# A change to a kernel

A Trainium2 kernel in raw Bass. Each change is traced through the code before it is run; then its result is given, and at the end why.

## The inputs

The reference program's inputs, by name, type and shape:

~~~text
x: float32 [16, 128, 160]
ctx_2048: float32 [16, 128, 256]
fside_S_0: float32 [128]
L0_xattn_W_q: float32 [160, 160]
L0_xattn_W_k: float32 [256, 160]
L0_xattn_W_v: float32 [256, 160]
L0_xattn_W_k_ip: float32 [256, 160]
L0_xattn_W_v_ip: float32 [256, 160]
L0_xattn_W_out: float32 [160, 160]
L0_xattn_b_out: float32 [160]
~~~

## The kernel

This version passes the check below. Parts that the changes do not touch are left out, as marked.

~~~python
from contextlib import ExitStack
import concourse.bass as bass
from concourse import mybir
F32 = mybir.dt.float32
F32R = mybir.dt.float32r
ALU = mybir.AluOpType
ACT = mybir.ActivationFunctionType
AX_X = mybir.AxisListType.X
B, S, C = 16, 128, 160
H, D = 20, 8
T, NIP, E = 124, 4, 256
TOK = T + NIP
EC = E // 128
CH = C // 2
CR = CH + 1
WIN = NIP + TOK
ROWS = 4 * D
HG = 4
G = H // HG
# ... lines 20 to 32 stand in the diff
        def sem(name):
            return ctx.enter_context(nc.semaphore(name))
        def two(make, name, *a):
            return [make(f"{name}{p}", *a) for p in range(2)]
        wq_sb = sb("wq_sb", [CH, 2, C])
        wq_scaled = sb("wq_scaled", [CH, 2, C])
        wk_sb = sb("wk_sb", [128, EC, C])
        wv_sb = sb("wv_sb", [128, EC, C])
        wkip_sb = sb("wkip_sb", [128, EC, C])
        wvip_sb = sb("wvip_sb", [128, EC, C])
# ... lines 43 to 48 stand in the diff
        ip_ss = sb("ip_ss", [B * NIP, 3])
        ipunit = sb("ipunit", [B * NIP, E])
        ipunitT = sb("ipunitT", [128, EC, B * NIP])
        kip_split = sb("kip_split", [CH, 2, 2, B * NIP], F32R)
        vip_sb = sb("vip_sb", [B * NIP, C])
        xT_sb = two(sb, "xT_sb", [CH, 2, S])
        xn_sb = two(sb, "xn_sb", [S, C])
# ... lines 56 to 61 left out
        main_rhs = two(sb, "main_rhs", [TOK, NPAIR, RW])
        negmax = two(sb, "negmax", [S, H])
        probs = two(sb, "probs", [S, H, T])
        probsT = two(sb, "probsT", [T, HG, S])
        norm2 = two(sb, "norm2", [S, H])
        small = two(sb, "small", [S, NPAIR, SMALL])
        ip_score = two(sb, "ip_score", [S, H, NIP])
        junk = sb("junk", [S, 2 * PG, T])
        one = sb("one", [128, 1])
        exponent = sb("exponent", [S, H])
        guard = sb("guard", [S, H])
        clamped = sb("clamped", [S, H])
        rnorm = sb("rnorm", [S, H])
        rden = sb("rden", [S, H])
        ip_stage = sb("ip_stage", [S, H, NIP])
        fused = sb("fused", [S, H, NIP])
        centred = sb("centred", [S, H, NIP])
        ip_exp_half = sb("ip_exp_half", [S, H, 2])
        ipmax = sb("ipmax", [S, H])
# ... lines 81 to 84 left out
        ip_probs = sb("ip_probs", [S, H, NIP])
        text = two(sb, "text", [S, C])
        vrep = two(sb, "vrep", [S, NIP, H, D])
# ... lines 88 to 92 left out
        out_sb = two(sb, "out_sb", [S, C])
        def bank(name):
            return ctx.enter_context(nc.psum_tensor(name, [128, BANK], F32))
        score_ps = two(bank, "score_ps")
        probsT_ps = two(bank, "probsT_ps")
        main_ps = two(bank, "main_ps")
        pa = bank("pa")
        pb = bank("pb")
# ... lines 101 to 107 left out
        s_wvip_in = sem("s_wvip_in")
        s_const_in = sem("s_const_in")
        s_vip_out = sem("s_vip_out")
        s_ctx_in = two(sem, "s_ctx_in")
        s_xT_in = two(sem, "s_xT_in")
        s_xn_in = two(sem, "s_xn_in")
        s_vrep_in = two(sem, "s_vrep_in")
        s_kst = sem("s_kst")
        s_qst = sem("s_qst")
        s_kd = two(sem, "s_kd")
# ... lines 118 to 123 stand in the diff
        s_iprn = sem("s_iprn")
        s_ipunit = sem("s_ipunit")
        s_ipunit_T = sem("s_ipunit_T")
        s_ipunitT = sem("s_ipunitT")
# ... lines 128 to 131 left out
        s_vip = sem("s_vip")
# ... lines 133 to 136 left out
        s_transp = sem("s_transp")
        s_main = sem("s_main")
# ... lines 139 to 143 left out
        s_exp = sem("s_exp")
        s_probsT = sem("s_probsT")
# ... lines 146 to 149 left out
        s_norm = sem("s_norm")
        s_stats = sem("s_stats")
        s_ipmax = sem("s_ipmax")
        s_rip = sem("s_rip")
        s_attn = sem("s_attn")
        s_oT = sem("s_oT")
        s_final = sem("s_final")
        s_ipcol = sem("s_ipcol")
        s_vcopy = sem("s_vcopy")
        s_rnorm = sem("s_rnorm")
        s_ipstage = sem("s_ipstage")
        s_fuse = sem("s_fuse")
        s_centred = sem("s_centred")
        s_ipsum = sem("s_ipsum")
        s_ipprobs = sem("s_ipprobs")
        s_text = sem("s_text")
        s_ipout = sem("s_ipout")
        block = ctx.enter_context(nc.Block())
        def windows(eng, window):
            for w in range(4):
                window(w, w % 2, w // 2, w)
# ... lines 171 to 177 stand in the diff
        def has_group(w, g, lag):
            return w is None or 0 <= G * w + g - lag < G * B
        def wait(eng, s, value):
            if isinstance(value, int) and value <= 0:
                return
            eng.wait_ge(s, value)
        def ip_output(eng, b, p, i):
            n = 1 - p
            wait(eng, s_vrep_in[n], 16 * (i - 1 + p))
            wait(eng, s_ipprobs, 2 * (b - 2))
            wait(eng, s_ipout, 3 * (b - 3))
            eng.tensor_tensor(ip_prod[:, :, :, :], vrep[n][:, :, :, :],
                               ip_probs[:, :, :].rearrange("s h m -> s m h").unsqueeze(3).broadcast_to([S, NIP, H, D]),
                               ALU.mult).then_inc(s_ipout, 1)
            r = ip_prod[:, :, :, :].rearrange("s m h d -> s m (h d)")
            wait(eng, s_ipout, 3 * (b - 3) + 1)
            eng.tensor_tensor(ip_half[:, :, :], r[:, 0:2, :], r[:, 2:4, :], ALU.add).then_inc(s_ipout, 1)
            wait(eng, s_ipout, 3 * (b - 3) + 2)
            wait(eng, s_attn, b - 3)
            eng.tensor_tensor(ip_out[:, :], ip_half[:, 0, :], ip_half[:, 1, :], ALU.add).then_inc(s_ipout, 1)
        def store_k(eng, n):
            for x in range(2):
                src = kq_split[:, x, :, :].rearrange("p a t -> p (a t)").bitcast(F32)
# ... lines 201 to 217 left out
        def _(sp):
# ... lines 219 to 227 left out
            sp.dma_start(ctxT_sb[1][:, :, NIP:TOK], ctxT[1]).then_inc(s_ctx_in[1], 16)
            sp.dma_start(xT_sb[1][:, :, :], xT[1]).then_inc(s_xT_in[1], 16)
            sp.wait_ge(s_zeros[0], 1)
            sp.wait_ge(s_kst, 32)
            load_k(sp, 0)
            sp.wait_ge(s_gstage, 1)
            sp.dma_start(main_rhs[0][:, :, D + 1:D + 1 + WIN],
# ... lines 235 to 241 stand in the diff
                if w == 1:
                    sp.wait_ge(s_vip, 1)
                    sp.dma_start(vip_d, vip_sb[:, :]).then_inc(s_vip_out, 16)
                if has(w) and has(w, ahead=1):
# ... lines 246 to 248 left out
                if has(w) and has(w, ahead=2):
                    wait(sp, s_gv_mm, b + 1)
                    sp.dma_start(ctxT_sb[p][:, :, NIP:TOK], ctxT[b + 2]).then_inc(s_ctx_in[p], 16)
                    sp.dma_start(xT_sb[p][:, :, :], xT[b + 2]).then_inc(s_xT_in[p], 16)
                if has(w) and has(w, ahead=1):
# ... lines 254 to 256 left out
                    load_q(sp, n)
                if has(w, lag=2):
                    if w == 2:
# ... lines 260 to 269 stand in the diff
                    sp.dma_start(main_rhs[n][:, :, D + 1:D + 1 + WIN],
                                 g_stage[:, :].unsqueeze(1).broadcast_to([TOK, NPAIR, WIN])).then_inc(s_grep[n], 16)
                if has(w, lag=3):
# ... lines 273 to 280 stand in the diff
            pool.memset(exponent[:, :], -0.5).then_inc(s_fill, 1)
            pool.memset(k_diag[1][:, :, :, :].bitcast(F32), 0.0).then_inc(s_zeros[1], 1)
# ... lines 283 to 288 stand in the diff
                src = ipunitT[:, :, bass.ds(b * NIP, NIP)].unsqueeze(2).broadcast_to([128, EC, 2, NIP])
                pool.tensor_copy(cols, src).then_inc(s_ipcol, 1)
            def k_columns(b):
                pool.tensor_copy(kq_split[:, 0:2, :, T:TOK].bitcast(F32),
                                 kip_split[:, :, :, bass.ds(b * NIP, NIP)].bitcast(F32)).then_inc(s_kcol, 1)
# ... lines 294 to 302 left out
            def v_columns(n, vst, mains):
                wait(pool, s_vstage, vst)
                wait(pool, s_main, mains)
                r = main_rhs[n]
                vs = v_stage[:, :].rearrange("t (r a d) -> t r a d", a=2, d=D)
                ones = one[0:T, 0:1].unsqueeze(2).broadcast_to([T, NPAIR, D])
# ... lines 309 to 314 stand in the diff
                n = 1 - p
# ... lines 316 to 328 stand in the diff
                    pool.tensor_tensor(text[p][:, :].rearrange("s (r a d) -> s r a d", a=2, d=D), v_sum,
                                       per_head(rden, D), ALU.mult).then_inc(s_text, 1)
                if has(w, lag=1):
                    wait(pool, s_max, G * b)
                    wait(pool, s_fuse, 2 * (b - 1))
                    pool.tensor_tensor(ip_stage[:, :, :], ip_score[n][:, :, :],
                                       one[:, 0:1].unsqueeze(2).broadcast_to([S, H, NIP]), ALU.mult).then_inc(s_ipstage, 1)
# ... lines 336 to 341 left out
                if has(w, lag=2):
                    wait(pool, s_ipmax, b - 1)
                    pool.tensor_tensor(centred[:, :, :], fused[:, :, :],
                                       ipmax[:, :].unsqueeze(2).broadcast_to([S, H, NIP]), ALU.subtract).then_inc(s_centred, 1)
                if has(w, lag=2):
                    wait(pool, s_ipexp, b - 1)
                    pool.tensor_tensor(ip_exp_half[:, :, :], ip_exp[:, :, 0:2], ip_exp[:, :, 2:4], ALU.add).then_inc(s_ipsum, 1)
                    wait(pool, s_ipsum, 2 * (b - 2) + 1)
# ... lines 350 to 362 stand in the diff
                    wait(pool, s_ipprobs, 2 * (b - 2) + 1)
                    wait(pool, s_ipout, 3 * (b - 3) + 1)
# ... lines 365 to 374 stand in the diff
            act.dma_start(wq_sb[:, :, :], wq).then_inc(s_wq_in, 16)
            act.wait_ge(s_wq_in, 16)
            act.activation(wq_scaled[:, :, :], wq_sb[:, :, :], ACT.Copy, scale=SCALE).then_inc(s_wq, 1)
            act.wait_ge(s_kq_mm, 1)
            act.activation(kq_split[:, 0:2, 0, 0:T], pb[0:CH, 0:2 * TOK].rearrange("p (x t) -> p x t", t=TOK)[:, :, 0:T],
                           ACT.Copy).then_inc(s_hi, 1)
# ... lines 381 to 388 left out
            def v_stages():
                act.activation(v_stage[:, :], pa[0:T, WIN:WIN + C], ACT.Copy).then_inc(s_vstage, 1)
            act.wait_ge(s_lo, 2)
            store_q(act, 0)
            act.wait_ge(s_fill, 2)
            act.wait_ge(s_gv_mm, 1)
            gv_stage()
# ... lines 396 to 405 stand in the diff
                        wait(act, s_qst, 64 * (b + 1))
                        act.activation(kq_split[:, :, 0, :], pb[0:CH, :].rearrange("p (x t) -> p x t", x=4),
                                       ACT.Copy).then_inc(s_hi, 1)
                    if g == 2 and has(w) and has(w, ahead=1):
                        wait(act, s_gv_mm, b + 2)
                        wait(act, s_grep[p], 16 * (i + 1))
                        gv_stage()
# ... lines 413 to 424 stand in the diff
                        act.activation(ip_exp[:, :, :], centred[:, :, :], ACT.Exp).then_inc(s_ipexp, 1)
                    if has(w):
                        act.wait_ge(s_max, grp + 1)
                        for j in range(HG):
                            h = HG * g + j
                            last = act.activation(probs[p][:, h, :], score_ps[(p * G + g) % 2][:, j * TOK:j * TOK + T],
# ... lines 431 to 436 stand in the diff
            dve.wait_ge(s_ipn_in, 16)
            dve.tensor_tensor_reduce(ip_junk[:, :], ip_sb[:, :], ip_sb[:, :], 1.0, 0.0, ALU.mult, ALU.add,
                                     ip_ss[:, 0:1]).then_inc(s_ipnorm, 1)
            dve.wait_ge(s_ipnorm, 1)
            dve.tensor_scalar(ip_ss[:, 1:2], ip_ss[:, 0:1], EPS2, None, ALU.max).then_inc(s_ipnorm, 1)
            dve.wait_ge(s_hi, 1)
            dve.tensor_tensor(kq_split[:, 0:2, 1, 0:T], pb[0:CH, 0:2 * TOK].rearrange("p (x t) -> p x t", t=TOK)[:, :, 0:T],
                              kq_split[:, 0:2, 0, 0:T], ALU.subtract).then_inc(s_lo, 1)
            dve.wait_ge(s_kiphi, 1)
            dve.tensor_tensor(kip_split[:, :, 1, :], probsT_ps[0][0:CH, 0:2 * B * NIP].rearrange("p (x t) -> p x t", x=2),
                              kip_split[:, :, 0, :], ALU.subtract).then_inc(s_kip, 1)
            dve.wait_ge(s_iprn, 1)
            dve.tensor_scalar(ipunit[:, :], ip_sb[:, :], ip_ss[:, 2:3], 0.5, ALU.mult, ALU.mult).then_inc(s_ipunit, 1)
            dve.wait_ge(s_hi, 2)
            dve.tensor_tensor(kq_split[:, 2:4, 1, :], score_ps[1][0:CH, 0:2 * S].rearrange("p (x t) -> p x t", x=2),
                              kq_split[:, 2:4, 0, :], ALU.subtract).then_inc(s_lo, 1)
# ... lines 453 to 481 stand in the diff
                        dve.tensor_tensor(attn_out[:, :], ip_out[:, :], text[n][:, :], ALU.add).then_inc(s_attn, 1)
                    if g == 4 and has(w, lag=2):
                        wait(dve, s_ipsum, 2 * (b - 1))
# ... lines 485 to 494 stand in the diff
                        wait(dve, s_store[n], 16 * (i - 2 + p))
                        dve.tensor_tensor(out_sb[n][:, :], pa[:, 0:C], xn_sb[n][:, :], ALU.add).then_inc(s_final, 1)
                    if g == 0 and has(w) and has(w, ahead=1):
                        wait(dve, s_hi, b + 3)
# ... lines 499 to 519 stand in the diff
                    if g == 3 and has(w, lag=3):
                        wait(dve, s_oT_tr, b - 2)
                        wait(dve, s_final_mm, b - 3)
                        dve.tensor_copy(oT[0:CH, :, :].rearrange("c a s -> c (a s)"), pa[0:CH, 0:2 * S]).then_inc(s_oT, 1)
                    if has(w):
                        wait(dve, s_scores, grp + 1)
                        if g == 0:
                            wait(dve, s_ipstage, b - 1)
                        sc = score_ps[(p * G + g) % 2][:, :].rearrange("s (h t) -> s h t", t=TOK)
                        dve.tensor_copy(ip_score[p][:, HG * g:HG * g + HG, :], sc[:, :, T:TOK])
                        dve.tensor_reduce(negmax[p][:, HG * g:HG * g + HG], sc[:, :, 0:T], AX_X, ALU.max,
                                          negate=True).then_inc(s_max, 1)
                    if g == 2 and w == 0:
# ... lines 533 to 538 stand in the diff
                for x in range(2):
                    for c in range(EC):
                        mm = pe.matmul(bank[0:CH, x * TOK:x * TOK + width], wk_sb[:, c, x * CH:(x + 1) * CH],
                                       ctxT_sb[n][:, c, NIP:NIP + width], start=(c == 0), stop=(c == EC - 1))
                return mm
            def project_q(bank, lo, n):
                for x in range(2):
                    for c in range(2):
                        mm = pe.matmul(bank[0:CH, lo + x * S:lo + (x + 1) * S], wq_scaled[:, c, x * CH:(x + 1) * CH],
                                       xT_sb[n][:, c, :], start=(c == 0), stop=(c == 1))
                return mm
            def gram_and_v(n):
                for lo, width, r in ((0, WIN, ctxT_sb[n]), (WIN, C, wv_sb)):
                    for c in range(EC):
                        mm = pe.matmul(pa[0:T, lo:lo + width], ctxT_sb[n][:, c, NIP:TOK], r[:, c, :],
# ... lines 554 to 560 left out
            for x in range(2):
                for c in range(EC):
                    mm = pe.matmul(probsT_ps[0][0:CH, x * B * NIP:(x + 1) * B * NIP], wkip_sb[:, c, x * CH:(x + 1) * CH],
# ... lines 564 to 567 left out
            project_q(score_ps[1], 0, 0).then_inc(s_kq_mm, 1)
            pe.wait_ge(s_ident_in, 16)
            pe.wait_ge(s_ipunit, 1)
            for c in range(EC):
                mm = pe.transpose(main_ps[1][:, c * B * NIP:(c + 1) * B * NIP], ipunit[:, c * 128:(c + 1) * 128],
                                  ident_sb[0:B * NIP, 0:B * NIP])
            mm.then_inc(s_ipunit_T, 1)
# ... lines 575 to 580 stand in the diff
            pe.wait_ge(s_lo, 2)
# ... lines 582 to 587 stand in the diff
                    grp = b * G + g
                    if g == 3 and has(w, lag=3):
                        wait(pe, s_attn, b - 2)
                        if has(w, ahead=1):
                            wait(pe, s_vstage, b + 2)
                        wait(pe, s_final, b - 3)
                        for c in range(2):
                            mm = pe.transpose(pa[0:CH, c * S:(c + 1) * S], attn_out[:, c * CH:(c + 1) * CH], ident_sb[:, :])
                        mm.then_inc(s_oT_tr, 1)
                    if has(w):
# ... lines 598 to 600 left out
                        wait(pe, s_exp, grp - 1)
                        pe.matmul(score_ps[(p * G + g) % 2][:, :], q_stack[p][:, g, :],
# ... lines 603 to 646 stand in the diff
                        wait(pe, s_ipcol, b + 3)
                        wait(pe, s_lo, b + 3)
                        project_k(pb, p, TOK)
                        project_q(pb, 2 * TOK, p).then_inc(s_kq_mm, 1)
                    if g == 1 and has(w) and has(w, ahead=1):
                        wait(pe, s_final, b - 3)
# ... lines 653 to 658 stand in the diff
    import concourse.bacc as bacc
    from concourse.bass_utils import run_bass_kernel_spmd
    def chunks(a, n):
        return np.ascontiguousarray(np.moveaxis(a.reshape(n, a.shape[0] // n, *a.shape[1:]), 0, 1))
    x = np.asarray(x)
    cx = np.asarray(ctx_2048)
    wk, wv, wkip, wvip = (np.asarray(a) for a in (L0_xattn_W_k, L0_xattn_W_v, L0_xattn_W_k_ip, L0_xattn_W_v_ip))
    wv_swapped = wv.reshape(E, NPAIR, 2, D)[:, :, ::-1].reshape(E, C)
    wout = np.asarray(L0_xattn_W_out)
# ... lines 668 to 671 left out
    arrays = {
# ... lines 673 to 676 left out
        "ipn": ip,
        "smask": np.ascontiguousarray(np.asarray(fside_S_0).reshape(S, 1)),
        "wq": chunks(np.asarray(L0_xattn_W_q), 2),
        "wk": chunks(wk, EC),
        "wv": chunks(wv_swapped, EC),
        "wkip": chunks(wkip, EC),
# ... lines 683 to 688 stand in the diff
            for name, a in arrays.items()}
    k_d = nc.dram_tensor("k_d", (2, C, 2, 2 * TOK), F32, kind="Internal").ap()
    q_d = nc.dram_tensor("q_d", (2, C, 2, 2 * S), F32, kind="Internal").ap()
    vip_d = nc.dram_tensor("vip_d", (B * NIP, C), F32, kind="Internal").ap()
    out = nc.dram_tensor("out", (B, S, C), F32, kind="ExternalOutput").ap()
    xattn_program(nc, **args, k_d=k_d, q_d=q_d, vip_d=vip_d, out=out)
    r = run_bass_kernel_spmd(nc, [arrays], core_ids=[0])
    return r.results[0]["out"]
~~~

## The check

Each version is built for the chip and then run in the instruction-level simulator with its race detector on. The run must end, and the outputs must be finite and agree with the reference within bounds. A version can fail by a data race, a semaphore race, a deadlock, NaN or inf, wrong values, a read of memory that it has not written, or a refusal by the build. The simulator fills memory that was never written with NaN and refuses most reads of bytes that still belong to an earlier tile. The race detector takes semaphore waits and drains, with what follows from them, as order. Queue order serves between TensorE's matmuls and transposes, except in the row-tile case below; on another engine it does not order a compute instruction's write after an earlier compute instruction's read, whatever the distance. It also counts as data races, when nothing orders them, two engines on one PSUM bank and 32-partition quadrant, reads included; two matmuls from different row tiles of one tiling mode into one bank and quadrant; and two Pool instructions in which different Q7 cores both read or both write the same 16 partitions, the cores being counted from each operand's start partition. A wait on an engine's compute instruction covers its earlier compute instructions. Most reads of SBUF or PSUM bytes last written under another tensor's name are refused, padding included.

## Change 1, to the kernel above

~~~diff
--- before.py
+++ after.py
@@ -20,13 +20,15 @@
 PG = HG // 2
 NPAIR = H // 2
 PARTED = 3
+TAIL = 3
+LAST = B - TAIL
 SCALE = float(D) ** -0.5
 EPS2 = 1e-24
 MAIN = D + 1 + NIP + T
 SMALL = 2 * (D + 1 + NIP)
 RW = SMALL + T
 BANK = 512
-def xattn_program(nc, xT, xn, ctxT, ipT, ipn, smask, wq, wk, wv, wkip, wvip, wout, ident, k_d, q_d, vip_d, out):
+def xattn_program(nc, xT, xn, ctxT, ipT, ipn, smask, wq, wk, wv, wkip, wvip, wout, ident, hmask, k_d, q_d, vip_d, out):
     with ExitStack() as ctx:
         def sb(name, shape, dt=F32):
             return ctx.enter_context(nc.sbuf_tensor(name, shape, dt))
@@ -43,6 +45,25 @@
         wout_sb = sb("wout_sb", [CR, 2, C])
         ident_sb = sb("ident_sb", [128, 128])
         smask_sb = sb("smask_sb", [S, 1])
+        hmask_sb = sb("hmask_sb", [CH, 2, H])
+        vipT_sb = sb("vipT_sb", [CH, 2, TAIL, NIP])
+        vspread = sb("vspread", [CH, TAIL, 2, H * NIP])
+        vw_sb = sb("vw_sb", [CH, TAIL, C])
+        tailT = [sb(f"tailT{k}", [CR, 3, S]) for k in range(TAIL)]
+        tail_rden = sb("tail_rden", [S, H])
+        tail_guard = sb("tail_guard", [S, H])
+        tail_clamped = sb("tail_clamped", [S, H])
+        tail_rnorm = sb("tail_rnorm", [S, H])
+        tail_text = sb("tail_text", [S, C])
+        tail_fused = sb("tail_fused", [S, H, NIP])
+        tail_centred = two(sb, "tail_centred", [S, H, NIP])
+        tail_exp = two(sb, "tail_exp", [S, H, NIP])
+        tail_max = sb("tail_max", [S, H])
+        tail_sum = sb("tail_sum", [S, H])
+        tail_rip = sb("tail_rip", [S, H])
+        tail_probs = two(sb, "tail_probs", [S, H, NIP])
+        tail_xn = sb("tail_xn", [S, C])
+        tail_out = sb("tail_out", [S, C])
         ipT_sb = sb("ipT_sb", [128, EC, B * NIP])
         ip_sb = sb("ip_sb", [B * NIP, E])
         ip_junk = sb("ip_junk", [B * NIP, E])
@@ -118,6 +139,25 @@
         s_qd = two(sem, "s_qd")
         s_grep = two(sem, "s_grep")
         s_store = two(sem, "s_store")
+        s_hmask_in = sem("s_hmask_in")
+        s_wout_in = sem("s_wout_in")
+        s_tail_xn_in = sem("s_tail_xn_in")
+        s_tail_store = sem("s_tail_store")
+        s_vipT_mm = sem("s_vipT_mm")
+        s_vipT = sem("s_vipT")
+        s_vspread = sem("s_vspread")
+        s_vw_mm = sem("s_vw_mm")
+        s_vw = sem("s_vw")
+        s_tail_tr = sem("s_tail_tr")
+        s_tail_T = sem("s_tail_T")
+        s_tail_mm = sem("s_tail_mm")
+        s_tail_stats = sem("s_tail_stats")
+        s_tail_rnorm = sem("s_tail_rnorm")
+        s_tail_text = sem("s_tail_text")
+        s_tail_chain = sem("s_tail_chain")
+        s_tail_centred = sem("s_tail_centred")
+        s_tail_exp = sem("s_tail_exp")
+        s_tail_probs = sem("s_tail_probs")
         s_fill = sem("s_fill")
         s_zeros = two(sem, "s_zeros")
         s_ipnorm = sem("s_ipnorm")
@@ -171,7 +211,7 @@
             with eng.Fori(2, B // 2 - 1) as i:
                 for p in range(2):
                     window(i * 2 + p, p, i, None)
-            for w in range(B - 2, B + 3):
+            for w in range(B - 2, B):
                 window(w, w % 2, w // 2, w)
         def has(w, lag=0, ahead=0):
             return w is None or 0 <= w - lag + ahead < B
@@ -235,7 +275,6 @@
                          g_stage[:, :].unsqueeze(1).broadcast_to([TOK, NPAIR, WIN])).then_inc(s_grep[0], 16)
             sp.dma_start(wvip_sb[:, :, :], wvip).then_inc(s_wvip_in, 16)
             sp.dma_start(smask_sb[:, :], smask).then_inc(s_const_in, 16)
-            sp.dma_start(wout_sb[:, :, :], wout).then_inc(s_const_in, 16)
             sp.wait_ge(s_zeros[1], 1)
             def window(b, p, i, w):
                 n = 1 - p
@@ -260,10 +299,11 @@
                         sp.wait_ge(s_vip_out, 16)
                     wait(sp, s_final, b - 3)
                     sp.dma_start(xn_sb[p][:, :], xn[b - 2]).then_inc(s_xn_in[p], 16)
-                    wait(sp, s_ipout, 3 * (b - 4) + 1)
-                    sp.dma_start(vrep[p][:, :, :, :].rearrange("s m h d -> s (m h d)"),
-                                 bass.AP(vip_d.tensor, vip_d.offset + (b - 2) * (NIP * C),
-                                         [[0, S], [1, NIP * C]])).then_inc(s_vrep_in[p], 16)
+                    if w is None or w - 2 < LAST:
+                        wait(sp, s_ipout, 3 * (b - 4) + 1)
+                        sp.dma_start(vrep[p][:, :, :, :].rearrange("s m h d -> s (m h d)"),
+                                     bass.AP(vip_d.tensor, vip_d.offset + (b - 2) * (NIP * C),
+                                             [[0, S], [1, NIP * C]])).then_inc(s_vrep_in[p], 16)
                 if has(w) and has(w, ahead=1):
                     wait(sp, s_main, NPAIR * b)
                     wait(sp, s_gstage, b + 2)
@@ -273,8 +313,18 @@
                     wait(sp, s_final, b - 2)
                     sp.dma_start(out[b - 3], out_sb[n][:, :]).then_inc(s_store[n], 16)
             windows(sp, window)
-            for p in range(2):
-                sp.wait_ge(s_store[p], 16 * (B // 2))
+            sp.dma_start(tail_xn[:, :], xn[B - 1]).then_inc(s_tail_xn_in, 16)
+            sp.wait_ge(s_final, LAST)
+            sp.dma_start(xn_sb[0][:, :], xn[B - 2]).then_inc(s_xn_in[0], 16)
+            sp.wait_ge(s_final, LAST + 1)
+            sp.dma_start(out[LAST], out_sb[1][:, :]).then_inc(s_store[1], 16)
+            sp.wait_ge(s_final, LAST + 2)
+            sp.dma_start(out[LAST + 1], out_sb[0][:, :]).then_inc(s_store[0], 16)
+            sp.wait_ge(s_final, LAST + 3)
+            sp.dma_start(out[LAST + 2], tail_out[:, :]).then_inc(s_tail_store, 16)
+            sp.wait_ge(s_store[0], 16 * (B // 2))
+            sp.wait_ge(s_store[1], 16 * (B // 2 - 1))
+            sp.wait_ge(s_tail_store, 16)
         @block.gpsimd
         def _(pool):
             pool.memset(one[:, :], 1.0)
@@ -283,6 +333,8 @@
             pool.memset(g_stage[:, :], 0.0)
             for n in range(2):
                 pool.memset(bass.AP(main_rhs[n], D, [[NPAIR * RW, TOK], [RW, NPAIR], [RW - 2 * D - 1, 2]]), 1.0)
+            for k in range(TAIL):
+                pool.memset(tailT[k][:, :, :], 1.0)
             pool.memset(oT[:, :, :], 1.0).then_inc(s_fill, 1)
             def ip_columns(b, p):
                 cols = bass.AP(ctxT_sb[p], 0, [[EC * WIN, 128], [WIN, EC], [TOK, 2], [1, NIP]])
@@ -309,6 +361,13 @@
                 pool.tensor_tensor(r[0:T, :, 0:D], vs[:, :, 0, :], ones, ALU.mult)
                 pool.tensor_tensor(r[0:T, :, RW - D:RW], vs[:, :, 1, :], ones, ALU.mult).then_inc(s_vcopy, 1)
             v_columns(0, 1, 0)
+            pool.wait_ge(s_hmask_in, 16)
+            pool.wait_ge(s_vipT, 1)
+            for k in range(TAIL):
+                pool.tensor_tensor(vspread[:, k, :, :].rearrange("p x (h m) -> p x h m", m=NIP),
+                                   vipT_sb[:, :, k, :].unsqueeze(2).broadcast_to([CH, 2, H, NIP]),
+                                   hmask_sb[:, :, :].unsqueeze(3).broadcast_to([CH, 2, H, NIP]),
+                                   ALU.mult).then_inc(s_vspread, 1)
             def per_head(t, width):
                 return t[:, :].rearrange("s (r a) -> s r a", a=2).unsqueeze(3).broadcast_to([S, NPAIR, 2, width])
             def window(b, p, i, w):
@@ -316,13 +375,13 @@
                 num = bass.AP(small[p], 0, [[NPAIR * SMALL, S], [SMALL, NPAIR], [SMALL - NIP, 2], [1, NIP]])
                 v_sum = bass.AP(small[p], NIP + 1, [[NPAIR * SMALL, S], [SMALL, NPAIR], [D, 2], [1, D]])
                 if has(w, lag=2):
-                    wait(pool, s_rnorm, b if w == B + 1 else b - 1)
+                    wait(pool, s_rnorm, b - 1)
                     pool.tensor_tensor(fused[:, :, :].rearrange("s (r a) m -> s r a m", a=2), num,
                                        per_head(rnorm, NIP), ALU.mult).then_inc(s_fuse, 1)
                     wait(pool, s_fuse, 2 * (b - 2) + 1)
                     wait(pool, s_ipstage, b - 1)
                     pool.tensor_tensor(fused[:, :, :], fused[:, :, :], ip_stage[:, :, :], ALU.add).then_inc(s_fuse, 1)
-                if has(w, lag=3) and (w is None or w < B):
+                if has(w, lag=3):
                     ip_output(pool, b, p, i)
                 if has(w, lag=2):
                     wait(pool, s_attn, b - 3)
@@ -350,13 +409,9 @@
                     pool.tensor_tensor(ipsum[:, :], ip_exp_half[:, :, 0], ip_exp_half[:, :, 1], ALU.add).then_inc(s_ipsum, 1)
                 if has(w, ahead=1):
                     v_columns(n, b + 2, NPAIR * b)
-                if w == B:
-                    heads = slice(0, HG * PARTED)
-                    wait(pool, s_stats, 3 * b)
-                    pool.tensor_tensor(rnorm[:, heads], clamped[:, heads], exponent[:, heads], ALU.pow).then_inc(s_rnorm, 1)
                 if has(w, lag=2):
                     if w == 2:
-                        pool.wait_ge(s_const_in, 16 * 2)
+                        pool.wait_ge(s_const_in, 16)
                     wait(pool, s_rip, b - 1)
                     pool.tensor_tensor(rip_masked[:, :], rip[:, :], smask_sb[:, 0:1].broadcast_to([S, H]),
                                        ALU.mult).then_inc(s_ipprobs, 1)
@@ -365,10 +420,20 @@
                     pool.tensor_tensor(ip_probs[:, :, :], ip_exp[:, :, :],
                                        rip_masked[:, :].unsqueeze(2).broadcast_to([S, H, NIP]), ALU.mult).then_inc(s_ipprobs, 1)
                 if has(w, lag=1):
-                    heads = slice(HG * PARTED if w == B else 0, H)
-                    wait(pool, s_stats, 3 * b + 3 if w == B else 3 * b)
-                    pool.tensor_tensor(rnorm[:, heads], clamped[:, heads], exponent[:, heads], ALU.pow).then_inc(s_rnorm, 1)
+                    wait(pool, s_stats, 3 * b)
+                    pool.tensor_tensor(rnorm[:, :], clamped[:, :], exponent[:, :], ALU.pow).then_inc(s_rnorm, 1)
             windows(pool, window)
+            pool.wait_ge(s_rnorm, B - 1)
+            num = bass.AP(small[0], 0, [[NPAIR * SMALL, S], [SMALL, NPAIR], [SMALL - NIP, 2], [1, NIP]])
+            pool.tensor_tensor(fused[:, :, :].rearrange("s (r a) m -> s r a m", a=2), num,
+                               per_head(rnorm, NIP), ALU.mult).then_inc(s_fuse, 1)
+            pool.wait_ge(s_fuse, 2 * (B - 2) + 1)
+            pool.wait_ge(s_ipstage, B - 1)
+            pool.tensor_tensor(fused[:, :, :], fused[:, :, :], ip_stage[:, :, :], ALU.add).then_inc(s_fuse, 1)
+            for k, heads in enumerate((slice(0, HG * PARTED), slice(HG * PARTED, H))):
+                pool.wait_ge(s_tail_stats, 3 * (k + 1))
+                pool.tensor_tensor(tail_rnorm[:, heads], tail_clamped[:, heads], exponent[:, heads],
+                                   ALU.pow).then_inc(s_tail_rnorm, 1)
         @block.scalar
         def _(act):
             act.dma_start(wk_sb[:, :, :], wk).then_inc(s_wk_in, 16)
@@ -396,10 +461,21 @@
             v_stages()
             act.wait_ge(s_qst, 64)
             load_q(act, 0)
+            act.dma_start(wout_sb[:, :, :], wout).then_inc(s_wout_in, 16)
+            act.dma_start(hmask_sb[:, :, :], hmask).then_inc(s_hmask_in, 16)
+            def transposed(t, tp):
+                wait(act, s_transp, t + 1)
+                wait(act, s_main, PG * t - PG)
+                act.activation(probsT[tp][:, :, :].rearrange("t h s -> t (h s)"), probsT_ps[tp][0:T, :],
+                               ACT.Copy).then_inc(s_probsT, 1)
             def window(b, p, i, w):
                 n = 1 - p
                 for g in range(G):
                     grp = b * G + g
+                    if g == 1 and w == 0:
+                        act.wait_ge(s_vw_mm, 1)
+                        act.activation(vw_sb[:, :, :].rearrange("p k c -> p (k c)"), main_ps[1][0:CH, 0:TAIL * C],
+                                       ACT.Copy).then_inc(s_vw, 1)
                     if g == 0 and has(w) and has(w, ahead=1):
                         wait(act, s_kq_mm, b + 3)
                         wait(act, s_kst, 32 * (b + 1))
@@ -413,12 +489,7 @@
                         wait(act, s_vcopy, b + 1)
                         v_stages()
                     if has_group(w, g, 2):
-                        t = grp - 2
-                        tp = (p * G + g) % 2
-                        wait(act, s_transp, t + 1)
-                        wait(act, s_main, PG * t - PG)
-                        act.activation(probsT[tp][:, :, :].rearrange("t h s -> t (h s)"), probsT_ps[tp][0:T, :],
-                                       ACT.Copy).then_inc(s_probsT, 1)
+                        transposed(grp - 2, (p * G + g) % 2)
                     if g == 2 and has(w, lag=2):
                         wait(act, s_centred, b - 1)
                         wait(act, s_ipprobs, 2 * (b - 2))
@@ -431,6 +502,23 @@
                                                   ACT.Exp, bias=negmax[p][:, h:h + 1])
                         last.then_inc(s_exp, 1)
             windows(act, window)
+            def turned(k, lo, hi, bank):
+                act.activation(tailT[k][0:CH, lo:hi, :], bank[0:CH, lo * S:hi * S].rearrange("c (a s) -> c a s", s=S),
+                               ACT.Copy).then_inc(s_tail_T, 1)
+            transposed(B * G - 2, 0)
+            act.wait_ge(s_tail_tr, 1)
+            turned(0, 0, 3, pa)
+            transposed(B * G - 1, 1)
+            for k in range(2):
+                act.wait_ge(s_tail_centred, k + 1)
+                act.activation(tail_exp[k][:, :, :], tail_centred[k][:, :, :], ACT.Exp).then_inc(s_tail_exp, 1)
+                if k == 0:
+                    act.wait_ge(s_tail_tr, 2)
+                    turned(1, 0, 2, score_ps[0])
+                    act.wait_ge(s_tail_tr, 3)
+                    turned(2, 0, 2, score_ps[1])
+                act.wait_ge(s_tail_tr, 4 + k)
+                turned(1 + k, 2, 3, score_ps[k])
         @block.vector
         def _(dve):
             dve.memset(k_diag[0][:, :, :, :].bitcast(F32), 0.0).then_inc(s_zeros[0], 1)
@@ -453,29 +541,41 @@
             dve.wait_ge(s_ipunit_T, 1)
             dve.tensor_copy(ipunitT[:, :, :].rearrange("p c t -> p (c t)"),
                             main_ps[1][:, 0:EC * B * NIP]).then_inc(s_ipunitT, 1)
+            dve.wait_ge(s_vipT_mm, 1)
+            dve.tensor_copy(vipT_sb[:, :, :, :].rearrange("p x k m -> p (x k m)"),
+                            main_ps[0][0:CH, 0:2 * TAIL * NIP]).then_inc(s_vipT, 1)
             dve.wait_ge(s_fill, 2)
-            def stats(b, n, g0, g1, before):
+            def stats(b, n, g0, g1, tiles, count, before):
                 heads = slice(HG * g0, HG * g1)
+                least, denom, kept = tiles
                 def paired(t):
                     return t[:, heads].rearrange("s (r a) -> s r a", a=2)
                 den = bass.AP(small[n], NIP + PG * g0 * SMALL, [[NPAIR * SMALL, S], [SMALL, PG * (g1 - g0)], [2 * D + 1, 2]])
-                wait(dve, s_norm, NPAIR * (b - 1) + PG * g1)
-                wait(dve, s_text, b - 1)
-                wait(dve, s_rnorm, b - 1)
-                dve.scalar_tensor_tensor(out=paired(guard), in0=den, scalar=EPS2, in1=den, op0=ALU.mult,
-                                         op1=ALU.mult).then_inc(s_stats, 1)
-                dve.reciprocal(paired(rden), den).then_inc(s_stats, 1)
-                wait(dve, s_stats, before + 1)
-                dve.tensor_tensor(clamped[:, heads], norm2[n][:, heads], guard[:, heads], ALU.max).then_inc(s_stats, 1)
+                dve.scalar_tensor_tensor(out=paired(least), in0=den, scalar=EPS2, in1=den, op0=ALU.mult,
+                                         op1=ALU.mult).then_inc(count, 1)
+                dve.reciprocal(paired(denom), den).then_inc(count, 1)
+                wait(dve, count, before + 1)
+                dve.tensor_tensor(kept[:, heads], norm2[n][:, heads], least[:, heads], ALU.max).then_inc(count, 1)
+            def norms(b, p, g):
+                wb = p if g >= 4 else 1 - p
+                gg = (g - 4) % G
+                if gg == 0:
+                    wait(dve, s_text, b - 1)
+                for r in range(PG):
+                    pair = (b * G + g - 4) * PG + r
+                    wait(dve, s_norm, pair - 1)
+                    wait(dve, s_main, pair + 1)
+                    for a in range(2):
+                        h = HG * gg + 2 * r + a
+                        u = main_ps[r][:, a * (T + SMALL):a * (T + SMALL) + T]
+                        dve.tensor_tensor_reduce(junk[:, 2 * r + a, :], u, probs[wb][:, h, :], 1.0, 0.0, ALU.mult,
+                                                 ALU.add, norm2[wb][:, h:h + 1])
+                    dve.tensor_copy(small[wb][:, PG * gg + r, :], main_ps[r][:, T:T + SMALL]).then_inc(s_norm, 1)
             def window(b, p, i, w):
                 n = 1 - p
                 for g in range(G):
                     grp = b * G + g
-                    if g == 2 and w == B:
-                        stats(b, n, 0, PARTED, 3 * (b - 1))
-                    if g == (3 if w is None or w <= B else 0) and has(w, lag=3):
-                        if w is not None and w >= B:
-                            ip_output(dve, b, p, i)
+                    if g == 3 and has(w, lag=3):
                         wait(dve, s_ipout, 3 * (b - 2))
                         wait(dve, s_text, b - 2)
                         wait(dve, s_oT_tr, b - 3)
@@ -485,10 +585,10 @@
                         wait(dve, s_ipprobs, 2 * (b - 2))
                         dve.reciprocal(rip[:, :], ipsum[:, :]).then_inc(s_rip, 1)
                     if g == 4 and has(w, lag=1):
-                        if w == B:
-                            stats(b, n, PARTED, G, 3 * b)
-                        else:
-                            stats(b, n, 0, G, 3 * (b - 1))
+                        wait(dve, s_norm, NPAIR * b)
+                        wait(dve, s_text, b - 1)
+                        wait(dve, s_rnorm, b - 1)
+                        stats(b, n, 0, G, (guard, rden, clamped), s_stats, 3 * (b - 1))
                     if g == 4 and has(w, lag=3):
                         wait(dve, s_final_mm, b - 2)
                         wait(dve, s_xn_in[n], 16 * (i - 1 + p))
@@ -499,21 +599,7 @@
                         dve.tensor_tensor(kq_split[:, :, 1, :], pb[0:CH, :].rearrange("p (x t) -> p x t", x=4),
                                           kq_split[:, :, 0, :], ALU.subtract).then_inc(s_lo, 1)
                     if has_group(w, g, 4):
-                        wb = p if g >= 4 else n
-                        gg = (g - 4) % G
-                        if gg == 0:
-                            wait(dve, s_text, b - 1)
-                        for r in range(PG):
-                            pair = grp * PG + r - 4 * PG
-                            wait(dve, s_norm, pair - 1)
-                            wait(dve, s_main, pair + 1)
-                            for a in range(2):
-                                h = HG * gg + 2 * r + a
-                                u = main_ps[r][:, a * (T + SMALL):a * (T + SMALL) + T]
-                                dve.tensor_tensor_reduce(junk[:, 2 * r + a, :], u, probs[wb][:, h, :], 1.0, 0.0, ALU.mult,
-                                                         ALU.add, norm2[wb][:, h:h + 1])
-                            dve.tensor_copy(small[wb][:, PG * gg + r, :],
-                                            main_ps[r][:, T:T + SMALL]).then_inc(s_norm, 1)
+                        norms(b, p, g)
                     if g == 1 and has(w, lag=2):
                         wait(dve, s_fuse, 2 * (b - 1))
                         dve.tensor_reduce(ipmax[:, :], fused[:, :, :], AX_X, ALU.max).then_inc(s_ipmax, 1)
@@ -533,6 +619,64 @@
                         dve.wait_ge(s_ipv_mm, 1)
                         dve.tensor_copy(vip_sb[:, :], main_ps[0][0:B * NIP, 0:C]).then_inc(s_vip, 1)
             windows(dve, window)
+            tiles = (tail_guard, tail_rden, tail_clamped)
+            def text_out(n, dst, denom):
+                v_sum = bass.AP(small[n], NIP + 1, [[NPAIR * SMALL, S], [SMALL, NPAIR], [D, 2], [1, D]])
+                per = denom[:, :].rearrange("s (r a) -> s r a", a=2).unsqueeze(3).broadcast_to([S, NPAIR, 2, D])
+                dve.tensor_tensor(dst[:, :].rearrange("s (r a d) -> s r a d", a=2, d=D), v_sum, per,
+                                  ALU.mult).then_inc(s_tail_text, 1)
+            def over_image_tokens(k):
+                dve.wait_ge(s_tail_exp, k + 1)
+                dve.tensor_reduce(tail_sum[:, :], tail_exp[k][:, :, :], AX_X, ALU.add).then_inc(s_tail_chain, 1)
+                dve.wait_ge(s_tail_chain, 2 * k + 1)
+                dve.reciprocal(tail_rip[:, :], tail_sum[:, :]).then_inc(s_tail_chain, 1)
+                dve.wait_ge(s_tail_chain, 2 * k + 2)
+                dve.scalar_tensor_tensor(out=tail_probs[k][:, :, :], in0=tail_exp[k][:, :, :], scalar=smask_sb[:, 0:1],
+                                         in1=tail_rip[:, :].unsqueeze(2).broadcast_to([S, H, NIP]), op0=ALU.mult,
+                                         op1=ALU.mult).then_inc(s_tail_probs, 1)
+            norms(B, 0, 0)
+            norms(B, 0, 1)
+            dve.wait_ge(s_norm, NPAIR * (B - 1) + PG * PARTED)
+            stats(B, 1, 0, PARTED, tiles, s_tail_stats, 0)
+            norms(B, 0, 2)
+            dve.wait_ge(s_fuse, 2 * (B - 1))
+            dve.tensor_reduce(ipmax[:, :], fused[:, :, :], AX_X, ALU.max).then_inc(s_ipmax, 1)
+            dve.wait_ge(s_ipmax, B - 1)
+            dve.tensor_tensor(tail_centred[0][:, :, :], fused[:, :, :],
+                              ipmax[:, :].unsqueeze(2).broadcast_to([S, H, NIP]), ALU.subtract).then_inc(s_tail_centred, 1)
+            norms(B, 0, 3)
+            dve.wait_ge(s_norm, NPAIR * B)
+            stats(B, 1, PARTED, G, tiles, s_tail_stats, 3)
+            dve.wait_ge(s_attn, LAST)
+            text_out(0, text[0], rden)
+            dve.wait_ge(s_tail_stats, 6)
+            text_out(1, tail_text, tail_rden)
+            dve.wait_ge(s_const_in, 16)
+            over_image_tokens(0)
+            dve.wait_ge(s_tail_mm, 1)
+            dve.wait_ge(s_xn_in[1], 16 * (B // 2 - 1))
+            dve.wait_ge(s_store[1], 16 * (B // 2 - 2))
+            dve.tensor_tensor(out_sb[1][:, :], pb[:, 0:C], xn_sb[1][:, :], ALU.add).then_inc(s_final, 1)
+            num = bass.AP(small[1], 0, [[NPAIR * SMALL, S], [SMALL, NPAIR], [SMALL - NIP, 2], [1, NIP]])
+            per = tail_rnorm[:, :].rearrange("s (r a) -> s r a", a=2).unsqueeze(3).broadcast_to([S, NPAIR, 2, NIP])
+            dve.wait_ge(s_tail_rnorm, 2)
+            dve.tensor_tensor(tail_fused[:, :, :].rearrange("s (r a) m -> s r a m", a=2), num, per,
+                              ALU.mult).then_inc(s_fuse, 1)
+            dve.wait_ge(s_fuse, 2 * (B - 1) + 1)
+            dve.tensor_tensor(tail_fused[:, :, :], tail_fused[:, :, :], ip_score[1][:, :, :], ALU.add).then_inc(s_fuse, 1)
+            dve.wait_ge(s_fuse, 2 * B)
+            dve.tensor_reduce(tail_max[:, :], tail_fused[:, :, :], AX_X, ALU.max).then_inc(s_ipmax, 1)
+            dve.wait_ge(s_ipmax, B)
+            dve.tensor_tensor(tail_centred[1][:, :, :], tail_fused[:, :, :],
+                              tail_max[:, :].unsqueeze(2).broadcast_to([S, H, NIP]), ALU.subtract).then_inc(s_tail_centred, 1)
+            dve.wait_ge(s_tail_mm, 2)
+            dve.wait_ge(s_xn_in[0], 16 * (B // 2))
+            dve.wait_ge(s_store[0], 16 * (B // 2 - 1))
+            dve.tensor_tensor(out_sb[0][:, :], probsT_ps[0][:, 0:C], xn_sb[0][:, :], ALU.add).then_inc(s_final, 1)
+            over_image_tokens(1)
+            dve.wait_ge(s_tail_mm, 3)
+            dve.wait_ge(s_tail_xn_in, 16)
+            dve.tensor_tensor(tail_out[:, :], probsT_ps[1][:, 0:C], tail_xn[:, :], ALU.add).then_inc(s_final, 1)
         @block.tensor
         def _(pe):
             def project_k(bank, n, width):
@@ -575,6 +719,12 @@
             pe.wait_ge(s_wv_in, 16)
             pe.wait_ge(s_ipcol, 1)
             gram_and_v(0).then_inc(s_gv_mm, 1)
+            pe.wait_ge(s_wvip_in, 16)
+            for x in range(2):
+                for c in range(EC):
+                    mm = pe.matmul(main_ps[0][0:CH, x * TAIL * NIP:(x + 1) * TAIL * NIP], wvip_sb[:, c, x * CH:(x + 1) * CH],
+                                   ipT_sb[:, c, LAST * NIP:B * NIP], start=(c == 0), stop=(c == EC - 1))
+            mm.then_inc(s_vipT_mm, 1)
             pe.wait_ge(s_ctx_in[1], 16)
             pe.wait_ge(s_xT_in[1], 16)
             pe.wait_ge(s_ipcol, 2)
@@ -582,6 +732,41 @@
             project_k(pb, 1, TOK)
             project_q(pb, 2 * TOK, 1).then_inc(s_kq_mm, 1)
             pe.wait_ge(s_fill, 2)
+            pe.wait_ge(s_wout_in, 16)
+            pe.wait_ge(s_ipunitT, 1)
+            for k in range(TAIL):
+                pe.wait_ge(s_vspread, k + 1)
+                for x in range(2):
+                    mm = pe.matmul(main_ps[1][0:CH, k * C:(k + 1) * C], vspread[:, k, x, :], wout_sb[0:CH, x, :],
+                                   start=(x == 0), stop=(x == 1))
+            mm.then_inc(s_vw_mm, 1)
+            def transposes(b, p, g):
+                tg, tb = (g - 2) % G, (p if g >= 2 else 1 - p)
+                tp = (p * G + g) % 2
+                wait(pe, s_exp, (b * G + g) - 1)
+                wait(pe, s_probsT, (b * G + g) - 3)
+                for j in range(HG):
+                    mm = pe.transpose(probsT_ps[tp][0:T, j * S:(j + 1) * S], probs[tb][:, HG * tg + j, :],
+                                      ident_sb[:, :])
+                mm.then_inc(s_transp, 1)
+            def mains(b, p, i, g, w):
+                mg, mb = (g - 3) % G, (p if g >= 3 else 1 - p)
+                mp = (p * G + g - 3) % 2
+                if mg == 0:
+                    wait(pe, s_grep[mb], 16 * (i + 1))
+                    wait(pe, s_vcopy, b + 1)
+                    if w == 0:
+                        pe.wait_ge(s_vip, 1)
+                    pe.wait_ge(s_vw, 1)
+                wait(pe, s_probsT, b * G + g - 2)
+                for r in range(PG):
+                    pair = (b * G + g) * PG + r - 3 * PG
+                    wait(pe, s_norm, pair - 1)
+                    blk = main_rhs[mb][0:T, PG * mg + r, :]
+                    pe.matmul(main_ps[r][:, 0:MAIN], probsT[mp][:, 2 * r, :], blk[:, RW - MAIN:RW],
+                              start=True, stop=True)
+                    pe.matmul(main_ps[r][:, MAIN:2 * MAIN], probsT[mp][:, 2 * r + 1, :], blk[:, 0:MAIN],
+                              start=True, stop=True).then_inc(s_main, 1)
             def window(b, p, i, w):
                 n = 1 - p
                 for g in range(G):
@@ -603,44 +788,20 @@
                                   k_diag[p][:, g, :, :].rearrange("r h t -> r (h t)"), start=True,
                                   stop=True).then_inc(s_scores, 1)
                     if has_group(w, g, 2):
-                        tg, tb = (g - 2) % G, (p if g >= 2 else n)
-                        tp = (p * G + g) % 2
-                        wait(pe, s_exp, grp - 1)
-                        wait(pe, s_probsT, grp - 3)
-                        for j in range(HG):
-                            mm = pe.transpose(probsT_ps[tp][0:T, j * S:(j + 1) * S], probs[tb][:, HG * tg + j, :],
-                                              ident_sb[:, :])
-                        mm.then_inc(s_transp, 1)
+                        transposes(b, p, g)
                     if g == 3 and has(w, lag=3):
-                        if w == 3:
-                            pe.wait_ge(s_const_in, 16 * 2)
                         wait(pe, s_oT, b - 2)
                         for c in range(2):
                             mm = pe.matmul(pa[:, 0:C], oT[:, c, :], wout_sb[:, c, :], start=(c == 0), stop=(c == 1))
                         mm.then_inc(s_final_mm, 1)
                     if w == 0 and g == 1:
-                        pe.wait_ge(s_wvip_in, 16)
+                        pe.wait_ge(s_vipT, 1)
                         for c in range(EC):
                             mm = pe.matmul(main_ps[0][0:B * NIP, 0:C], ipT_sb[:, c, :], wvip_sb[:, c, :],
                                            start=(c == 0), stop=(c == EC - 1))
                         mm.then_inc(s_ipv_mm, 1)
                     if has_group(w, g, 3):
-                        mg, mb = (g - 3) % G, (p if g >= 3 else n)
-                        mp = (p * G + g - 3) % 2
-                        if mg == 0:
-                            wait(pe, s_grep[mb], 16 * (i + 1))
-                            wait(pe, s_vcopy, b + 1)
-                            if w == 0:
-                                pe.wait_ge(s_vip, 1)
-                        wait(pe, s_probsT, grp - 2)
-                        for r in range(PG):
-                            pair = grp * PG + r - 3 * PG
-                            wait(pe, s_norm, pair - 1)
-                            blk = main_rhs[mb][0:T, PG * mg + r, :]
-                            pe.matmul(main_ps[r][:, 0:MAIN], probsT[mp][:, 2 * r, :], blk[:, RW - MAIN:RW],
-                                      start=True, stop=True)
-                            pe.matmul(main_ps[r][:, MAIN:2 * MAIN], probsT[mp][:, 2 * r + 1, :], blk[:, 0:MAIN],
-                                      start=True, stop=True).then_inc(s_main, 1)
+                        mains(b, p, i, g, w)
                     if g == 4 and has(w) and has(w, ahead=2):
                         wait(pe, s_ctx_in[p], 16 * (i + 2))
                         wait(pe, s_xT_in[p], 16 * (i + 2))
@@ -653,6 +814,47 @@
                         wait(pe, s_vstage, b + 1)
                         gram_and_v(n).then_inc(s_gv_mm, 1)
             windows(pe, window)
+            def turn_text(k, src, bank):
+                for x in range(2):
+                    mm = pe.transpose(bank[0:CH, x * S:(x + 1) * S], src[:, x * CH:(x + 1) * CH], ident_sb[:, :])
+                return mm
+            def turn_probs(src, bank):
+                return pe.transpose(bank[0:H * NIP, 2 * S:3 * S], src[:, :, :].rearrange("s h m -> s (h m)"), ident_sb[:, :])
+            def project_text(k, bank):
+                for x in range(2):
+                    pe.matmul(bank[:, 0:C], tailT[k][:, x, :], wout_sb[:, x, :], start=(x == 0), stop=False)
+            def project_probs(k, bank):
+                return pe.matmul(bank[:, 0:C], tailT[k][0:H * NIP, 2, :], vw_sb[:, k, :], start=False, stop=True)
+            transposes(B, 0, 0)
+            pe.wait_ge(s_text, LAST + 1)
+            pe.wait_ge(s_ipprobs, 2 * (LAST + 1))
+            pe.wait_ge(s_final, LAST)
+            turn_text(0, text[1], pa)
+            turn_probs(ip_probs, pa).then_inc(s_tail_tr, 1)
+            mains(B, 0, B // 2, 0, B)
+            transposes(B, 0, 1)
+            mains(B, 0, B // 2, 1, B)
+            pe.wait_ge(s_tail_T, 1)
+            project_text(0, pb)
+            project_probs(0, pb).then_inc(s_tail_mm, 1)
+            mains(B, 0, B // 2, 2, B)
+            pe.wait_ge(s_tail_text, 1)
+            turn_text(1, text[0], score_ps[0]).then_inc(s_tail_tr, 1)
+            pe.wait_ge(s_tail_text, 2)
+            turn_text(2, tail_text, score_ps[1]).then_inc(s_tail_tr, 1)
+            pe.wait_ge(s_tail_probs, 1)
+            turn_probs(tail_probs[0], score_ps[0]).then_inc(s_tail_tr, 1)
+            pe.wait_ge(s_probsT, B * G)
+            pe.wait_ge(s_tail_T, 2)
+            project_text(1, probsT_ps[0])
+            pe.wait_ge(s_tail_T, 3)
+            project_text(2, probsT_ps[1])
+            pe.wait_ge(s_tail_T, 4)
+            project_probs(1, probsT_ps[0]).then_inc(s_tail_mm, 1)
+            pe.wait_ge(s_tail_probs, 2)
+            turn_probs(tail_probs[1], score_ps[1]).then_inc(s_tail_tr, 1)
+            pe.wait_ge(s_tail_T, 5)
+            project_probs(2, probsT_ps[1]).then_inc(s_tail_mm, 1)
 def kernel(x, ctx_2048, fside_S_0, L0_xattn_W_q, L0_xattn_W_k, L0_xattn_W_v, L0_xattn_W_k_ip, L0_xattn_W_v_ip,
            L0_xattn_W_out, L0_xattn_b_out):
     import numpy as np
@@ -683,6 +885,7 @@
         "wvip": chunks(wvip, EC),
         "wout": wout_rows,
         "ident": np.eye(128, dtype=np.float32),
+        "hmask": np.ascontiguousarray(np.repeat(np.eye(H, dtype=np.float32), D, axis=0).reshape(2, CH, H).transpose(1, 0, 2)),
     }
     nc = bacc.Bacc("TRN2", target_bir_lowering=False, num_devices=1)
     args = {name: nc.dram_tensor(name, a.shape, mybir.dt.from_np(a.dtype), kind="ExternalInput").ap()
~~~

### Trace

1. Hunks in order.
- Constants: `TAIL = 3`, `LAST = 13`; new input `hmask`.
- SBUF: `hmask_sb`, `vipT_sb`, `vspread`, `vw_sb`, `tailT[0..2]` and the `tail_*` tiles, roughly 13 KiB per partition.
- Nineteen new semaphores.
- `windows` stops after w = 15.
- SP: `wout` leaves, the `vrep` load is skipped for batch 13, and the last xn loads and stores are explicit.
- Pool: `tailT` memsets, the `vspread` products, no special cases at w == B, and a tail that fuses batch 14 and raises `tail_rnorm`.
- ACT: two DMAs, the `vw_sb` copy, `transposed` factored out, and a tail with `turned`.
- DVE: `vipT_sb` copy, `stats` given `tiles` and `count`, `norms` factored out, and a tail for batches 13 to 15.
- PE: matmuls for vipT and vw, factored `transposes` and `mains`, and a tail using pa, pb, score_ps and probsT_ps.
- Host: the `hmask` array.

2. Preamble values. vipT is wvip chunk.T @ ipT columns 52..63, an 80 x 12 result per x, which `vipT_sb` holds as (x k m). `hmask` reshaped to [80, 2, 20] picks c // 8 == h. `vspread[:, k, x, :]` is 80 x 80, and its transpose against `wout_sb[0:CH, x, :]` gives [80 (h m), 160]. Three groups take 480 of 512 columns in main_ps[1]. Each start clears bits only after the prior group is complete, so the sums stand.

3. Does the preamble deadlock? DVE waits `s_vipT_mm`; PE gives it after gram_and_v(0) and `s_wvip_in`. SP issues wvip after `s_gstage` 1, which ACT raises after `s_gv_mm` 1, already given by PE. ACT needs `s_lo` 2, raised by DVE before its new wait. Pool gets `s_vstage` 1 and hmask from ACT before ACT's loop. PE then gets three `s_vspread`, and ACT's w = 0, g = 1 copy gets `s_vw_mm`. No cycle shows in the printed lines; lines 294 to 302 are left out.

4. main_ps[1] ownership: PE waits `s_ipunitT` before the vw matmuls, and `pe.wait_ge(s_vw, 1)` stands before the first mains at w = 0, g = 3. main_ps[0]: the vip matmul waits `s_vipT` 1. Both hand-overs have their wait.

5. Loads and stores. xn_sb[1] is loaded at windows 3,5,..,15: seven, 112, matching `16 * (B // 2 - 1)`. xn_sb[0] gets seven plus the tail load after `s_final` 13, giving 128. Stores: `s_store[0]` reaches 7 with batch 12, 8 with batch 14; `s_store[1]` reaches 6 with batch 11, 7 with batch 13. The DVE waits 96 and 112 match. The vrep[0] wait at w = 15 is 16*7, from seven even windows. `s_const_in` now totals 16, and both remaining waits ask 16.

6. Tail group numbers. norms(16, 0, 0): gg = (0-4)%5 = 1, pairs 152 and 153, group 76; group 75 was done at w = 15, g = 4. After two calls s_norm is 156 = 150 + 6, so `stats` over three groups is whole. transposes(16, 0, 0) is group 78 and waits s_exp 79 and s_probsT 77. mains(16, .., 0) is group 77 and waits s_probsT 78. mains 78 and 79 wait 79 and 80. ACT's transposed(78) waits s_main 154, transposed(79) waits 156; both are supplied. No stall.

7. Pool tail and fused. s_fuse is 28 after w = 15, then 29 and 30. Is `centred`'s read of fused done before the overwrite? Pool waited s_ipexp 14 in w = 15, which ACT gives after s_centred 14. DVE's read closed through s_ipmax 14. DVE adds 31 and 32 only after seeing 30, so no wait is met by mixed increments.

8. text[0] in `text_out(0, text[0], rden)`: the old batch 12 reader is attn, closed by `dve.wait_ge(s_attn, LAST)`. rden of batch 14 reaches DVE through s_stats 45, s_rnorm 15 and s_fuse 30. tail_rip is rewritten for k = 1 after s_tail_mm 2, which follows s_tail_probs 1 through PE and ACT.

9. pa in the tail: PE waits s_final 13, then writes text[1] and ip_probs turned into columns 0 to 383; one `s_tail_tr` increment follows both, and ACT reads once. pb: its last readers closed through s_hi and s_lo into the K and Q reloads. The probs matmul accumulates with start=False after two text matmuls in the same bank.

10. score_ps[0] in the tail. Before PE's first write, `s_exp` 80 was waited, so the old scores are read. PE then runs:
`turn_text(1, text[0], score_ps[0])`, s_tail_tr 2;
`turn_text(2, tail_text, score_ps[1])`, s_tail_tr 3;
`pe.wait_ge(s_tail_probs, 1)`;
`turn_probs(tail_probs[0], score_ps[0])`, s_tail_tr 4, which writes columns 256..383 on partitions 0..79.
ACT, at k = 0, first issues the Exp with s_tail_exp 1, then `act.wait_ge(s_tail_tr, 2)` and `turned(1, 0, 2, score_ps[0])`, a read of columns 0..255 on partitions 0..79, raising s_tail_T to 2.

11. Does anything order that read before the turn_probs write? The write's one new condition is s_tail_probs 1, raised by DVE in `over_image_tokens(0)`. That waits s_tail_exp 1, which ACT raises before the turned read. DVE's other waits there are s_tail_chain, s_const_in, s_tail_stats 6 and s_attn; none follows s_tail_T 2. PE's earlier wait is only s_tail_T 1, for pa. Its `pe.wait_ge(s_tail_T, 2)` stands after turn_probs. In the other direction, turned needs s_tail_tr 2 only, so the read is not forced after the write at 4 either.

12. Different columns do not help. The Trainium skill's PSUM page says two engines in one bank and 32-partition quadrant collide whatever the address, and that the guard must be by bank and quadrant. Here both touch quadrants 0, 1 and 2 of score_ps[0]. The ACT read and the PE write are unordered.

13. The twin case, `turn_probs(tail_probs[1], score_ps[1])`: PE has waited s_tail_T 3 beforehand, so turned(2, 0, 2, score_ps[1]) is finished. This one is ordered. probsT_ps[0] and [1] are taken after `s_probsT` B*G = 80, and DVE reads each after s_tail_mm 2 and 3.

14. Operand checks: Pool touches only SBUF, each VectorE add takes at most one PSUM input, PSUM writes are fp32, and tailT's memset precedes the s_fill 2 that ACT waited on.

15. Weighing: arithmetic and counts appear sound and the program should run to an end. The one fault found is the missing order between ACT's read and PE's write in score_ps[0]. It follows from the semaphores on every schedule, so the forecast is a PSUM bank race.

Verdict before the run: it fails with a data race (chance of passing: 6 in 100).

### Result

The version failed with a data race.

~~~text
PsumBankConflict: PSUM bank conflict (core 0): PE WRITE(score_ps0) and the earlier Activation READ(score_ps0) both use PSUM bank 0, partitions 0-31, and nothing orders them: the earlier instruction is Activation instruction #478 and engine PE is only synchronized with Activation instructions through #477.
Prior Instruction I-1229 : ACT Activation wait:S[s_tail_tr]>=2 out=[dt.float32@tailT1_set:[[384, 80], [1, 256]]] in=[dt.float32@score_ps0_set:[[512, 80], [1, 256]], 0, 1, 0] func=ActivationFunctionType.Copy  update:S[s_tail_T]++1
Current Instruction I-3140 :  PE Matmult wait:S[s_tail_probs]>=1 out=[dt.float32@score_ps0_set+256:[[512, 80], [1, 128]]] in=[dt.float32@ident_sb_set:[[128, 128], [1, 128]], dt.float32@tail_probs0_set:[[80, 128], [1, 80]]] start_tensor_calc=True stop_tensor_calc=True is_transpose=True tile_size=(128, 128) tile_position=(0, 0)  update:S[s_tail_tr]++1
~~~

## Trying a fix

Step 11 found this fault. I-1229 is `turned(1, 0, 2, score_ps[0])`, Activation instruction #478; I-3140 is `turn_probs(tail_probs[0], score_ps[0])`. The Exp behind `s_tail_probs` likely explains #477. The existing wait for `s_tail_T` 2 must precede that write; the `score_ps[1]` twin already has its wait.

~~~diff
--- before.py
+++ after.py
@@ -844,7 +844,7 @@
             turn_text(2, tail_text, score_ps[1]).then_inc(s_tail_tr, 1)
             pe.wait_ge(s_tail_probs, 1)
+            pe.wait_ge(s_tail_T, 2)
             turn_probs(tail_probs[0], score_ps[0]).then_inc(s_tail_tr, 1)
             pe.wait_ge(s_probsT, B * G)
-            pe.wait_ge(s_tail_T, 2)
             project_text(1, probsT_ps[0])
             pe.wait_ge(s_tail_T, 3)
~~~

The second `s_tail_T` increment comes from the ACT read itself, so the moved wait orders that read before the PE write. No deadlock follows: the read needs only `s_tail_tr` 2, which PE raises earlier, and ACT's preceding Exp does not need `turn_probs`. No count changes, and `project_text(1, probsT_ps[0])` stays behind the same wait. The remaining risk is a later fault in the long tail that this race hid. Chance of passing: 85 in 100.

The patched version passed the check.

The pass bears out the order that the patch supplies (not run on a chip). It cures the fault: the read ends before the write to the same bank begins. The wait only moves up two lines, so the change stays whole, and the one overlap given up is the forbidden one. By the code, placing `turn_probs` after `project_text(1, probsT_ps[0])` would order the pair too. The forecast's hidden fault did not appear.

## Why change 1 failed

The decisive rule is on the Trainium skill's PSUM page: two engines must not meet in one bank and 32-partition quadrant, whatever the columns. Before the change the tail had no such sharing of a score bank: the projection and its transposes went through `pa`. On a chip, the page says, such a collision raises an error and spoils reads; whether the two would overlap in time there was not run.

The trace in hindsight. Steps 10 to 12 decided it and hold: the two instructions, the chain that ends before the read, and the rule of bank and quadrant. The counts of steps 5 to 7 agree on recounting: seven loads give 112, `s_norm` reaches 156, `s_fuse` 30. Step 9's closing of pb, "through s_hi and s_lo into the K and Q reloads", rests partly on left-out lines, and so does step 3's search for a deadlock. The patched version's pass settles both for the checker.

To carry over. When a change lets two engines use one PSUM bank and 32-partition quadrant, check that the second access waits, directly or through a chain, for the completion of the first or of a later compute instruction on the first one's engine. A semaphore chain that leaves that engine one instruction earlier does not cover it, even at disjoint columns.
